# A change to a kernel

A Trainium2 kernel in raw Bass. Each change is traced through the code before it is run; then its result is given, and at the end why.

## The inputs

From the reference program:

~~~python
kernel_name = 'mk_sandwich_d1_jaxref_r4_087db0'
_drawn_inputs = setup_inputs
def setup_inputs(seed: int=0):
    np.random.seed(seed)
    _w = jnp.asarray
    def _L0_attn_setup():
        import jax, jax.numpy as jnp
        import numpy as np
        N_EMBED = 512
        N_HEAD = 16
        HEAD_DIM = N_EMBED // N_HEAD
        def _rotate(x):
            x1, x2 = jnp.split(x, 2, axis=-1)
            return jnp.concatenate((-x2, x1), axis=-1)
        key = jax.random.key(seed)
        k1, k2, k3 = jax.random.split(key, 3)
        B, T = (2, 512)
        x = jax.random.normal(k1, (B, T, N_EMBED), dtype=jnp.float32)
        w_attn = jax.random.normal(k2, ((N_HEAD + 2) * HEAD_DIM, N_EMBED), dtype=jnp.float32) * 0.02
        w_out = jax.random.normal(k3, (N_EMBED, N_EMBED), dtype=jnp.float32) * 0.02
        return {'x': x, 'w_attn': w_attn, 'w_out': w_out}
    _L0_attn_in = _L0_attn_setup()
    def _L0_ffn_setup():
        import jax, jax.numpy as jnp
        import numpy as np
        key = jax.random.key(seed)
        k1, k2, k3, k4 = jax.random.split(key, 4)
        B, S, D_IN, D_OUT = (4, 1024, 512, 512)
        x = jax.random.normal(k1, (B, S, D_IN), dtype=jnp.float32)
        weight = jax.random.normal(k2, (D_OUT, D_IN), dtype=jnp.float32) * 0.02
        scale_weight = jax.random.uniform(k3, (D_OUT,), dtype=jnp.float32, minval=0.5, maxval=1.5)
        bias = jax.random.normal(k4, (D_OUT,), dtype=jnp.float32) * 0.02
        return {'x': x, 'weight': weight, 'scale_weight': scale_weight, 'bias': bias}
    _L0_ffn_in = _L0_ffn_setup()
    _d = {'L0_attn_x': _L0_attn_in['x'], 'L0_attn_w_attn': _L0_attn_in['w_attn'], 'L0_attn_w_out': _L0_attn_in['w_out'], 'L0_ffn_weight': _L0_ffn_in['weight'], 'L0_ffn_scale_weight': _L0_ffn_in['scale_weight'], 'L0_ffn_bias': _L0_ffn_in['bias']}
    _x0 = _d['L0_attn_x']
    _d['L0_attn_x'] = jax.random.normal(jax.random.fold_in(jax.random.key(seed), 1), (1, 2048, 512), dtype=_x0.dtype)
    del _x0
    return _d
def setup_inputs(seed=0):
    import zlib
    import numpy as np
    out = dict(_drawn_inputs(seed))
    spreads = {}
    factors = {}
    for name, (base, spread) in spreads.items():
        noise = np.random.default_rng([zlib.crc32(name.encode()), seed]).standard_normal(out[name].shape)
        drawn = base * np.exp(spread * noise) if base else spread * noise
        out[name] = jnp.asarray(drawn.astype(out[name].dtype))
    for name, factor in factors.items():
        out[name] = (out[name] * factor).astype(out[name].dtype)
    return out
~~~

## The kernel

This version passes the check below. Parts that the changes do not touch are left out, as marked.

~~~python
from contextlib import ExitStack
import concourse.bass as bass
from concourse import mybir
F32 = mybir.dt.float32
F32R = mybir.dt.float32r
ALU = mybir.AluOpType
ACT = mybir.ActivationFunctionType
AX = mybir.AxisListType
P = 128
T = 2048
E = 512
D = 32
H = E // D
QKV = E + 2 * D
KE = E // P
TILES = T // P
QB = 512
NQB = T // QB
UT = QB // P
HG = P // D
NG = NQB * H // HG
KC = T // P
KB = T // QB
QROWS = 3 * D
MROW = QROWS
AROWS = QROWS + 2
SCALE = float(D) ** -0.5
EPS = 1e-5
PV_LAG = 4
PRING = 8
MAXUNITS = HG * UT * KB
MAX_PLAN = [0, 2, 6, 6, 3, 3, 6, 6, 6, 6, 6, 6, 6, 2, 0, 0]
assert sum(MAX_PLAN) == MAXUNITS and len(MAX_PLAN) == KC
TAKE_STEP = PV_LAG
FILLS = 3 * HG
def build(nc, x, w_qkv_t, w_out_t, w_ffn_t, ffn_scale, ffn_bias, cos, sin, eye, out):
    x_t = x.rearrange("b (t p) e -> p (b t) e", p=P)
    out_t = out.rearrange("b (t p) e -> p (b t) e", p=P)
    with ExitStack() as ctx:
        def sb(name, shape, dt=F32):
            return ctx.enter_context(nc.sbuf_tensor(name, shape, dt))
        def psum(name, shape):
            return ctx.enter_context(nc.psum_tensor(name, shape, F32))
        def sem(name):
            return ctx.enter_context(nc.semaphore(name))
        wout = sb("wout", [P, KE, E])
        wffn = sb("wffn", [P, KE, E])
        bias_b = sb("bias_b", [P, E])
# ... lines 49 to 57 left out
        k_op = sb("k_op", [AROWS, T], F32R)
        q_op = sb("q_op", [AROWS, 2, HG, QB], F32R)
        v_sb = sb("v_sb", [P, KC, D])
        probs = sb("probs", [P, PRING, HG * QB])
        pair_sum = sb("pair_sum", [P, 2, HG * QB])
        wqkv = pair_sum[:].rearrange("p b n -> p (b n)")[:, 0:KE * QKV].rearrange("p (k n) -> p k n", k=KE)
        max_part = sb("max_part", [P, HG * UT, KB])
        neg_max = sb("neg_max", [P, HG * UT])
        nm_hi = sb("nm_hi", [HG * UT, P], F32R)
        nm_lo = sb("nm_lo", [HG * UT, P], F32R)
        o_sb = sb("o_sb", [P, QB])
        den_sb = sb("den_sb", [P, QB])
        rden = sb("rden", [P, QB])
        def room(slot, n, size=E):
            return probs[:, slot, 0:n * size].rearrange("p (n e) -> p n e", n=n)
        x_in = [room(0, 4), room(1, 4)]
        xln = room(2, 4)
        xT = room(3, 2)
        q_rot = probs[:, 3, 2 * E:4 * E].rearrange("p (n e) -> p n e", n=2)
        rot_a = room(4, 1, E + D)[:, 0, :]
# ... lines 78 to 81 left out
        yn = probs[:, 2, 0:2 * E].rearrange("p (n e) -> p n e", n=2)
        xl2 = probs[:, 2, 2 * E:4 * E].rearrange("p (n e) -> p n e", n=2)
        x2T = probs[:, 3, 0:2 * E].rearrange("p (n e) -> p n e", n=2)
        zb = probs[:, 3, 2 * E:4 * E].rearrange("p (n e) -> p n e", n=2)
        att_t = room(4, 4)
        zn = probs[:, 5, 0:2 * E].rearrange("p (n e) -> p n e", n=2)
        o_t = probs[:, 5, 2 * E:4 * E].rearrange("p (n e) -> p n e", n=2)
        st_a = sb("st_a", [P, 4, 6])
        mv_a = sb("mv_a", [P, 4, 2])
        sd_a = sb("sd_a", [P, 4])
        rs_a = sb("rs_a", [P, 4])
        st_e = sb("st_e", [P, 3, 6])
        mv_e = sb("mv_e", [P, 3, 2, 2])
        sd_e = sb("sd_e", [P, 3, 2])
        rs_e = sb("rs_e", [P, 3, 2])
        nm_e = sb("nm_e", [P, 2])
        s_ps = psum("s_ps", [P, 2, 2 * QB])
        mx_ps = psum("mx_ps", [P, 2, QB])
        o_ps = psum("o_ps", [P, QB])
        den_ps = psum("den_ps", [P, QB])
        w_loaded = sem("w_loaded")
        t_loaded = sem("t_loaded")
        e_loaded = sem("e_loaded")
        x_loaded = [sem("x_loaded0"), sem("x_loaded1")]
# ... lines 106 to 108 left out
        stats_a = sem("stats_a")
        std_a = sem("std_a")
        normed = sem("normed")
        x_turned = sem("x_turned")
        xT_ready = sem("xT_ready")
        qkv_done = sem("qkv_done")
        v_taken = sem("v_taken")
# ... lines 116 to 120 left out
        mx_done = sem("mx_done")
        mx_reduced = sem("mx_reduced")
# ... lines 123 to 126 left out
        qk_done = sem("qk_done")
        exp_done = sem("exp_done")
# ... lines 129 to 132 left out
        den_taken = sem("den_taken")
# ... lines 134 to 138 left out
        y_stat = sem("y_stat")
# ... lines 140 to 148 left out
        x2_turned = sem("x2_turned")
        x2T_ready = sem("x2T_ready")
        z_done = sem("z_done")
        z_biased = sem("z_biased")
# ... lines 153 to 157 left out
        stored = [sem("stored0"), sem("stored1")]
        def wait(eng, s, n):
            if not isinstance(n, int) or n > 0:
                eng.wait_ge(s, n)
        def span(eng, first, last, end, body):
            for i in range(first):
                body(i)
            with eng.Fori(first, end - last) as i:
                body(i)
            for i in range(end - last, end):
                body(i)
        PAIRS = NG // 2
        SLOT_CHUNKS = NQB + 1
        def has(tile):
            return not isinstance(tile, int) or 0 <= tile < TILES
        block = ctx.enter_context(nc.Block())
        @block.sync
        def _(sp):
# ... lines 176 to 190 left out
            def fill(g, b):
                for h in range(HG):
                    rows = slice(h * D, (h + 1) * D)
                    for at, part in enumerate((q_hi, q_hi, q_lo)):
                        sp.dma_start(q_op[at * D:(at + 1) * D, b, h, :].bitcast(F32),
                                     part[rows, bass.ds(g, 1), :]).then_inc(q_filled[b], 16)
            def fill_max(g, b):
                wait(sp, neg_split, 2 * (g + 1))
                for at, part in enumerate((nm_hi, nm_lo)):
                    sp.dma_start(q_op[MROW + at:MROW + at + 1, b, :, :].rearrange("r h (u q) -> r (h u) q", u=UT)
                                 .bitcast(F32), part[:].bitcast(F32)).then_inc(m_filled, 16)
# ... lines 202 to 205 left out
            def turn(j):
                for b in range(2):
                    g = 2 * j + b
                    if isinstance(g, int) and g + 1 == NG:
                        break
                    wait(sp, qk_done, 2 * KC * g)
                    fill(g + 1, 1 - b)
                    fill_max(g + 1, 1 - b)
            span(sp, 1, 1, PAIRS, turn)
            sp.wait_ge(att_ready, NG)
            sp.wait_ge(pv_done, NG * KC)
            sp.wait_ge(pairs_summed, NG * KC // 2)
            def slots(j):
                for u in range(4):
# ... lines 220 to 233 left out
        def _(pool):
            nc.gpsimd.memset(ones[:], 1.0).then_inc(const_set, 1)
            nc.gpsimd.memset(eps[:], EPS).then_inc(const_set, 1)
            pool.wait_ge(const_set, 2)
            nc.gpsimd.memset(k_op[MROW:MROW + 2, :].bitcast(F32), 1.0).then_inc(const_set, 1)
            pool.wait_ge(e_loaded, 64)
            pool.wait_ge(const_set, 3)
            for k in range(KE):
                nc.gpsimd.tensor_tensor(wffn[:, k, :], wffn[:, k, :], scale_b[:], ALU.mult).then_inc(scaled, 1)
            def turn(j):
                for i in range(KC):
                    n = j * KC + i
                    wait(pool, exp_done, 4 * n + 4)
                    wait(pool, den_done, n - 1)
                    c = 2 * i % PRING
                    nc.gpsimd.tensor_tensor(pair_sum[:, i % 2, :], probs[:, c, :], probs[:, c + 1, :],
                                            ALU.add).then_inc(pairs_summed, 1)
            span(pool, 1, 1, PAIRS, turn)
            def slots(j):
                for u in range(4):
                    s = 4 * j + u
                    if has(s - 1):
                        t, r = s - 1, (u - 1) % 4
                        pool.wait_ge(y_normed, t + 1)
                        pool.wait_ge(xe_loaded[r], 16 * ((j if r < 3 else j - 1) + 1))
                        wait(pool, xl2_ready, t - 3)
                        wait(pool, o_ready, t - 3)
                        nc.gpsimd.tensor_tensor(x1[:, r, :], xe_in[:, r, :], yn[:, (u - 1) % 2, :],
                                                ALU.add).then_inc(x1_ready, 1)
                    if has(s - 4):
                        pool.wait_ge(zn_ready, s - 3)
                        wait(pool, stored[u % 2], 16 * (2 * j - 2 + u // 2))
                        nc.gpsimd.tensor_tensor(o_t[:, u % 2, :], x1[:, u, :], zn[:, u % 2, :],
                                                ALU.add).then_inc(o_ready, 1)
            span(pool, 1, 1, SLOT_CHUNKS, slots)
        @block.scalar
        def _(act):
            act.wait_ge(const_set, 3)
            def chunk(j):
                act.wait_ge(stats_a, j + 1)
                nc.scalar.activation(sd_a[:], mv_a[:, :, 1], ACT.Sqrt, bias=eps[:, 0:1]).then_inc(std_a, 1)
                def take_xT(u):
                    t = 4 * j + u
                    act.wait_ge(x_turned, t + 1)
                    wait(act, qkv_done, t - 1)
                    nc.scalar.activation(xT[:, u % 2, :], mx_ps[:, u % 2, :], ACT.Copy).then_inc(xT_ready, 1)
                def take_v(u):
                    t = 4 * j + u
                    act.wait_ge(qkv_done, t + 1)
                    nc.scalar.activation(v_sb[:, bass.ds(t, 1), :],
                                         s_ps[:, u % 2, E + D:QKV].unsqueeze(1), ACT.Copy).then_inc(v_taken, 1)
                def take_hi(u):
                    t = 4 * j + u
                    act.wait_ge(q_turned, t + 1)
                    nc.scalar.activation(q_hi[:, bass.ds(4 * j, 4), u * P:(u + 1) * P].bitcast(F32R),
                                         o_ps[:].rearrange("p (q n) -> p q n", q=KE), ACT.Copy).then_inc(hi_taken, 1)
                    nc.scalar.activation(k_op[0:QROWS, bass.ds(t * P, P)],
                                         den_ps[0:QROWS, 0:P], ACT.Copy).then_inc(hi_taken, 1)
                take_xT(0)
                take_xT(1)
                take_v(0)
                take_xT(2)
                take_v(1)
                take_hi(0)
                take_xT(3)
                take_v(2)
                take_hi(1)
                take_v(3)
                take_hi(2)
                take_hi(3)
            span(act, 1, 0, NQB, chunk)
            act.wait_ge(lo_taken, 2 * TILES)
            act.wait_ge(q_turned, TILES)
            def turn(j):
                for i in range(2 * KC):
                    b, c = divmod(i, KC)
                    if c == TAKE_STEP and not (isinstance(j, int) and j == 0 and b == 0):
                        act.wait_ge(den_done, (2 * j + b) * KC // 2)
                        wait(act, den_inv, 2 * j + b - 1)
                        nc.scalar.activation(den_sb[:], den_ps[:], ACT.Copy).then_inc(den_taken, 1)
                    n = j * 2 * KC + i
                    for p in range(2):
                        act.wait_ge(qk_done, 2 * n + p + 1)
                        if p == 0:
                            wait(act, pv_done, n - PRING + 1)
                            wait(act, pairs_summed, j * KC + (i // 2 - PRING // 2 + 1))
                        nc.scalar.activation(probs[:, i % PRING, p * 2 * QB:(p + 1) * 2 * QB], s_ps[:, p, :],
                                             ACT.Exp, scale=SCALE).then_inc(exp_done, 1)
            span(act, 1, 1, PAIRS, turn)
            act.wait_ge(den_done, NG * KC // 2)
            act.wait_ge(den_inv, NG - 1)
            nc.scalar.activation(den_sb[:], den_ps[:], ACT.Copy).then_inc(den_taken, 1)
            def std(stat, done, k, t, r):
                act.wait_ge(stat, t + 1)
                nc.scalar.activation(sd_e[:, k, r:r + 1], mv_e[:, k, r, 1:2], ACT.Sqrt,
                                     bias=eps[:, 0:1]).then_inc(done, 1)
            def slots(j):
                for u in range(4):
                    s = 4 * j + u
                    if has(s - 1):
                        std(y_stat, y_std, 0, s - 1, (u - 1) % 2)
                    if has(s - 2):
                        std(x1_stat, x1_std, 1, s - 2, u % 2)
                    if has(s - 3):
                        act.wait_ge(x2_turned, s - 2)
                        wait(act, z_done, s - 4)
                        nc.scalar.activation(x2T[:, (u - 3) % 2, :], mx_ps[:, (u - 3) % 2, :],
                                             ACT.Copy).then_inc(x2T_ready, 1)
                    if has(s - 4):
                        std(z_stat, z_std, 2, s - 4, u % 2)
                    if has(s - 1):
                        act.wait_ge(y_coef, s)
                        wait(act, x1_ready, s - 2)
                        nc.scalar.activation(yn[:, (u - 1) % 2, :], s_ps[:, (u - 1) % 2, 0:E], ACT.Identity,
                                             bias=nm_e[:, (u - 1) % 2:(u - 1) % 2 + 1],
                                             scale=rs_e[:, 0, (u - 1) % 2:(u - 1) % 2 + 1]).then_inc(y_normed, 1)
            span(act, 1, 1, SLOT_CHUNKS, slots)
        @block.vector
        def _(dve):
            dve.wait_ge(t_loaded, 48)
            CHUNK_STEPS = 3 + 1 + 4 * 4
            def chunk_pair(i):
                for b in range(2):
                    j = 2 * i + b
                    own = [CHUNK_STEPS * j]
                    def step(ins):
                        own[0] = own[0] + 1
                        ins.then_inc(dve_step, 1)
                    def settle():
                        dve.wait_ge(dve_step, own[0])
                    dve.wait_ge(x_loaded[b], 16 * (i + 1))
                    for u in range(4):
                        nc.vector.bn_stats(st_a[:, u, :], x_in[b][:, u, :])
                    nc.vector.drain()
                    for u in range(4):
                        ins = nc.vector.bn_aggr(mv_a[:, u, :], st_a[:, u, :])
                        if u < 3:
                            step(ins)
                        else:
                            ins.then_inc(stats_a, 1)
                    dve.wait_ge(std_a, j + 1)
                    step(nc.vector.reciprocal(rs_a[:], sd_a[:]))
                    settle()
                    for u in range(4):
                        wait(dve, x_turned, 4 * j + u - 3)
                        nc.vector.tensor_scalar(xln[:, u, :], x_in[b][:, u, :], mv_a[:, u, 0:1], rs_a[:, u:u + 1],
                                                ALU.subtract, ALU.mult).then_inc(normed, 1)
                    def rotate(u):
                        t = 4 * j + u
                        n = H + 1
                        src = s_ps[:, u % 2, 0:E + D].rearrange("p (h two d) -> p h two d", two=2, d=D // 2)
                        ra = rot_a.rearrange("p (h d) -> p h d", d=D)
                        rb = rot_b.rearrange("p (h two d) -> p h two d", two=2, d=D // 2)
                        cs = cos_sb[:, bass.ds(t, 1), :].to_broadcast([P, n, D])
                        sn = sin_sb[:, bass.ds(t, 1), :]
                        dve.wait_ge(qkv_done, t + 1)
                        dve.wait_ge(v_taken, t + 1)
                        settle()
                        step(nc.vector.tensor_tensor(
                            ra, s_ps[:, u % 2, 0:E + D].rearrange("p (h d) -> p h d", d=D), cs, ALU.mult))
                        for half in range(2):
                            step(nc.vector.tensor_tensor(
                                rb[:, :, half, :], src[:, :, 1 - half, :],
                                sn[:, :, half * D // 2:(half + 1) * D // 2].to_broadcast([P, n, D // 2]), ALU.mult))
                        settle()
                        wait(dve, q_turned, t - 1)
                        step(nc.vector.tensor_tensor(q_rot[:, u % 2, :], rot_a[:, 0:E], rot_b[:, 0:E], ALU.add))
                        nc.vector.tensor_tensor(k3[:, u % 2, :].rearrange("p (n d) -> p n d", n=3),
                                                rot_a[:, E:E + D].unsqueeze(1).to_broadcast([P, 3, D]),
                                                rot_b[:, E:E + D].unsqueeze(1).to_broadcast([P, 3, D]),
                                                ALU.add).then_inc(rotated, 1)
                        settle()
                        dve.wait_ge(rotated, t + 1)
                    def take_lo(u):
                        t = 4 * j + u
                        dve.wait_ge(hi_taken, 2 * t + 2)
                        at = (slice(None), bass.ds(4 * j, 4), slice(u * P, (u + 1) * P))
                        nc.vector.tensor_tensor(q_lo[at].bitcast(F32R), o_ps[:].rearrange("p (q n) -> p q n", q=KE),
                                                q_hi[at], ALU.subtract).then_inc(lo_taken, 1)
                        kl = k_op[D:2 * D, bass.ds(t * P, P)]
                        nc.vector.tensor_tensor(kl, den_ps[D:2 * D, 0:P], kl.bitcast(F32),
                                                ALU.subtract).then_inc(lo_taken, 1)
                    rotate(0)
                    rotate(1)
                    rotate(2)
                    take_lo(0)
                    rotate(3)
                    take_lo(1)
                    take_lo(2)
                    take_lo(3)
            span(dve, 1, 0, NQB // 2, chunk_pair)
            def reduce_units(g, first, count):
                for k in range(first, first + count):
                    n = g * MAXUNITS + k
                    dve.wait_ge(mx_done, n + 1)
                    nc.vector.tensor_reduce(max_part[:, k // KB, k % KB:k % KB + 1], mx_ps[:, k % 2, :], AX.X,
                                            ALU.max).then_inc(mx_reduced, 1)
            def negate(g):
                dve.wait_ge(mx_reduced, (g + 1) * MAXUNITS)
                wait(dve, neg_turned, g)
                nc.vector.tensor_reduce(neg_max[:], max_part[:], AX.X, ALU.max, negate=True).then_inc(neg_ready, 1)
            def split(g):
                dve.wait_ge(neg_turned, g + 1)
# ... lines 437 to 457 left out
            def turn(j):
                for b in range(2):
                    g = 2 * j + b
                    more = not (isinstance(g, int) and g + 1 == NG)
                    before = not (isinstance(g, int) and g == 0)
                    first = 0
                    for c in range(KC):
                        if c == TAKE_STEP and before:
                            take(g - 1)
                        if more:
                            reduce_units(g + 1, first, MAX_PLAN[c])
                            first += MAX_PLAN[c]
                            if MAX_PLAN[c] and first == MAXUNITS:
                                negate(g + 1)
                                split(g + 1)
                        if c == TAKE_STEP and before:
                            invert(g - 1)
                        if c == TAKE_STEP + 1 and before:
                            finish(g - 1)
# ... lines 477 to 480 left out
            def stats(src, k, r, stat, t):
                nc.vector.bn_stats(st_e[:, k, :], src)
                nc.vector.drain()
                nc.vector.bn_aggr(mv_e[:, k, r, :], st_e[:, k, :]).then_inc(stat, 1)
# ... lines 485 to 487 left out
            def slots(j):
                for u in range(4):
                    s = 4 * j + u
                    if has(s - 1):
                        t, r = s - 1, (u - 1) % 2
                        dve.wait_ge(y_done, t + 1)
                        wait(dve, y_normed, t - 1)
                        stats(s_ps[:, r, 0:E], 0, r, y_stat, t)
                    if has(s - 2):
                        t, r = s - 2, u % 2
                        dve.wait_ge(x1_ready, t + 1)
                        wait(dve, xl2_ready, t - 1)
                        stats(x1[:, (u - 2) % 4, :], 1, r, x1_stat, t)
                    if has(s - 4):
                        t, r = s - 4, u % 2
                        dve.wait_ge(z_done, t + 1)
                        wait(dve, zn_ready, t)
                        nc.vector.tensor_tensor(zb[:, r, :], s_ps[:, r, E:2 * E], bias_b[:], ALU.add).then_inc(z_biased, 1)
                        dve.wait_ge(z_biased, t + 1)
                        stats(zb[:, r, :], 2, r, z_stat, t)
                    if has(s - 1):
                        t, r = s - 1, (u - 1) % 2
                        dve.wait_ge(y_std, t + 1)
                        nc.vector.reciprocal(rs_e[:, 0, r:r + 1], sd_e[:, 0, r:r + 1]).then_inc(y_inv, 1)
                        dve.wait_ge(y_inv, t + 1)
                        nc.vector.tensor_scalar(nm_e[:, r:r + 1], mv_e[:, 0, r, 0:1], rs_e[:, 0, r:r + 1], -1.0,
# ... lines 514 to 530 left out
        def _(pe):
            def turn_tile(dst, src):
                for k in range(KE):
                    last = nc.tensor.transpose(dst[:, k * P:(k + 1) * P], src[:, k * P:(k + 1) * P], ident[:])
                return last
            pe.wait_ge(t_loaded, 48)
            pe.wait_ge(w_loaded, 16)
            def chunk(j):
                def turn_x(u):
                    t = 4 * j + u
                    pe.wait_ge(normed, t + 1)
                    wait(pe, xT_ready, t - 1)
                    turn_tile(mx_ps[:, u % 2, :], xln[:, u, :]).then_inc(x_turned, 1)
                def project(u):
                    t = 4 * j + u
                    pe.wait_ge(xT_ready, t + 1)
                    wait(pe, rotated, t - 1)
                    wait(pe, v_taken, t - 1)
                    for cols in (slice(0, E), slice(E, QKV)):
                        for k in range(KE):
                            last = nc.tensor.matmul(s_ps[:, u % 2, cols], xT[:, u % 2, k * P:(k + 1) * P],
                                                    wqkv[:, k, cols], start=(k == 0), stop=(k == KE - 1))
                    last.then_inc(qkv_done, 1)
                def turn_qk(u):
                    t = 4 * j + u
                    pe.wait_ge(rotated, t + 1)
                    wait(pe, lo_taken, 2 * t)
                    turn_tile(o_ps[:], q_rot[:, u % 2, :])
                    nc.tensor.transpose(den_ps[0:QROWS, 0:P], k3[:, u % 2, :], ident[:]).then_inc(q_turned, 1)
                turn_x(0)
                turn_x(1)
                project(0)
                turn_x(2)
                project(1)
                turn_qk(0)
                turn_x(3)
                project(2)
                turn_qk(1)
                project(3)
                turn_qk(2)
                turn_qk(3)
            span(pe, 1, 0, NQB, chunk)
            def max_units(g, b, first, count):
                for k in range(first, first + count):
                    h, u, kb = k // (UT * KB), k // KB % UT, k % KB
                    n = g * MAXUNITS + k
                    wait(pe, mx_reduced, n - 1)
                    nc.tensor.matmul(mx_ps[:, k % 2, :], q_op[0:QROWS, b, h, u * P:(u + 1) * P],
                                     k_op[0:QROWS, kb * QB:(kb + 1) * QB], start=True, stop=True).then_inc(mx_done, 1)
            def turn_max(g):
                pe.wait_ge(neg_ready, g + 1)
                nc.tensor.transpose(mx_ps[0:HG * UT, 0, 0:P], neg_max[:], ident[:]).then_inc(neg_turned, 1)
            def scores(n, b, c, p):
                wait(pe, exp_done, 2 * n + p - 1)
                for h in (2 * p, 2 * p + 1):
                    last = nc.tensor.matmul(s_ps[:, p, (h % 2) * QB:(h % 2 + 1) * QB], k_op[:, c * P:(c + 1) * P],
                                            q_op[:, b, h, :], start=True, stop=True)
                last.then_inc(qk_done, 1)
            def weighted_sum(n, c):
                pe.wait_ge(exp_done, 2 * n + 2)
                for h in range(HG):
                    last = nc.tensor.matmul(o_ps[h * D:(h + 1) * D, :], v_sb[:, c, :],
                                            probs[:, c % PRING, h * QB:(h + 1) * QB],
                                            start=(c == 0), stop=(c == KC - 1))
                last.then_inc(pv_done, 1)
            def total(n, i):
                pe.wait_ge(pairs_summed, n + 1)
                for h in range(HG):
                    last = nc.tensor.matmul(den_ps[h * D:(h + 1) * D, :], ones[:],
                                            pair_sum[:, i % 2, h * QB:(h + 1) * QB],
                                            start=(i == 0), stop=(i == KC // 2 - 1))
                last.then_inc(den_done, 1)
            def lagged(g, c):
                if c == 0:
                    wait(pe, o_taken, g)
                    wait(pe, den_taken, g)
                weighted_sum(g * KC + c, c)
                if c % 2:
                    total(g * (KC // 2) + c // 2, c // 2)
            pe.wait_ge(const_set, 3)
            pe.wait_ge(lo_taken, 2 * TILES)
            pe.wait_ge(hi_taken, 2 * TILES)
            pe.wait_ge(q_filled[0], 16 * FILLS)
            max_units(0, 0, 0, MAXUNITS)
            turn_max(0)
            def turn(j):
                for b in range(2):
                    g = 2 * j + b
                    more = not (isinstance(g, int) and g + 1 == NG)
                    first = 0
                    pe.wait_ge(m_filled, 32 * (g + 1))
                    for c in range(KC):
                        scores(g * KC + c, b, c, 0)
                        count = MAX_PLAN[c] if more else 0
                        if count and first == 0:
                            pe.wait_ge(q_filled[1 - b], 16 * FILLS * (j + 1 + b))
                            pe.wait_ge(neg_split, 2 * (g + 1))
                        max_units(g + 1, 1 - b, first, count // 2)
                        scores(g * KC + c, b, c, 1)
                        max_units(g + 1, 1 - b, first + count // 2, count - count // 2)
                        first += count
                        if count and first == MAXUNITS:
                            turn_max(g + 1)
                        if c >= PV_LAG:
                            lagged(g, c - PV_LAG)
                        elif not (isinstance(g, int) and g == 0):
                            lagged(g - 1, KC + c - PV_LAG)
            span(pe, 1, 1, PAIRS, turn)
            for c in range(KC - PV_LAG, KC):
                lagged(NG - 1, c)
            pe.wait_ge(scaled, KE)
            pe.wait_ge(e_loaded, 64)
            def slots(j):
                for u in range(4):
                    s = 4 * j + u
                    if has(s - 3):
                        t = s - 3
                        pe.wait_ge(xl2_ready, t + 1)
                        wait(pe, x2T_ready, t - 1)
                        turn_tile(mx_ps[:, (u - 3) % 2, :], xl2[:, (u - 3) % 2, :]).then_inc(x2_turned, 1)
                    if has(s):
                        pe.wait_ge(att_loaded[u], 16 * (j + 1))
                        wait(pe, y_normed, s - 1)
                        for k in range(KE):
                            last = nc.tensor.matmul(s_ps[:, u % 2, 0:E], att_t[:, u, k * P:(k + 1) * P],
                                                    wout[:, k, :], start=(k == 0), stop=(k == KE - 1))
                        last.then_inc(y_done, 1)
                    if has(s - 3):
                        t, r = s - 3, (u - 3) % 2
                        pe.wait_ge(x2T_ready, t + 1)
                        wait(pe, z_biased, t - 1)
                        for k in range(KE):
                            last = nc.tensor.matmul(s_ps[:, r, E:2 * E], x2T[:, r, k * P:(k + 1) * P],
                                                    wffn[:, k, :], start=(k == 0), stop=(k == KE - 1))
                        last.then_inc(z_done, 1)
            span(pe, 1, 1, SLOT_CHUNKS, slots)
def kernel(**inputs):
# ... lines 668 to 674 left out
    def by_tile(a):
        return np.ascontiguousarray(a.reshape(TILES, P, D).transpose(1, 0, 2))
# ... lines 677 to 688 left out
    args = [nc.dram_tensor(n, a.shape, mybir.dt.from_np(a.dtype), kind="ExternalInput").ap() for n, a in arrays.items()]
    out = nc.dram_tensor("out", (1, T, E), F32, kind="ExternalOutput").ap()
# ... lines 691 to 694 left out
~~~

## The check

Each version is built for the chip and then run in the instruction-level simulator with its race detector on. The run must end, and the outputs must be finite and agree with the reference within bounds. A version can fail by a data race, a semaphore race, a deadlock, NaN or inf, wrong values, a read of memory that it has not written, or a refusal by the build. The simulator fills memory that was never written with NaN and refuses most reads of bytes that still belong to an earlier tile.

## Change 1, to the kernel above

~~~diff
--- before.py
+++ after.py
@@ -28,8 +28,8 @@
 EPS = 1e-5
 PV_LAG = 4
 PRING = 8
-MAXUNITS = HG * UT * KB
-MAX_PLAN = [0, 2, 6, 6, 3, 3, 6, 6, 6, 6, 6, 6, 6, 2, 0, 0]
+MAXUNITS = HG * UT * KB // 2
+MAX_PLAN = [0, 1, 3, 3, 2, 2, 3, 3, 3, 3, 3, 3, 2, 1, 0, 0]
 assert sum(MAX_PLAN) == MAXUNITS and len(MAX_PLAN) == KC
 TAKE_STEP = PV_LAG
 FILLS = 3 * HG
@@ -61,7 +61,7 @@
         probs = sb("probs", [P, PRING, HG * QB])
         pair_sum = sb("pair_sum", [P, 2, HG * QB])
         wqkv = pair_sum[:].rearrange("p b n -> p (b n)")[:, 0:KE * QKV].rearrange("p (k n) -> p k n", k=KE)
-        max_part = sb("max_part", [P, HG * UT, KB])
+        max_part = sb("max_part", [P, HG * UT, KB // 2])
         neg_max = sb("neg_max", [P, HG * UT])
         nm_hi = sb("nm_hi", [HG * UT, P], F32R)
         nm_lo = sb("nm_lo", [HG * UT, P], F32R)
@@ -71,7 +71,7 @@
         def room(slot, n, size=E):
             return probs[:, slot, 0:n * size].rearrange("p (n e) -> p n e", n=n)
         x_in = [room(0, 4), room(1, 4)]
-        xln = room(2, 4)
+        xln = [room(2, 4), room(6, 4)]
         xT = room(3, 2)
         q_rot = probs[:, 3, 2 * E:4 * E].rearrange("p (n e) -> p n e", n=2)
         rot_a = room(4, 1, E + D)[:, 0, :]
@@ -95,8 +95,8 @@
         sd_e = sb("sd_e", [P, 3, 2])
         rs_e = sb("rs_e", [P, 3, 2])
         nm_e = sb("nm_e", [P, 2])
-        s_ps = psum("s_ps", [P, 2, 2 * QB])
-        mx_ps = psum("mx_ps", [P, 2, QB])
+        s_ps = psum("s_ps", [P, 2, QB])
+        mx_ps = psum("mx_ps", [P, 2, 2 * QB])
         o_ps = psum("o_ps", [P, QB])
         den_ps = psum("den_ps", [P, QB])
         w_loaded = sem("w_loaded")
@@ -162,8 +162,9 @@
         def span(eng, first, last, end, body):
             for i in range(first):
                 body(i)
-            with eng.Fori(first, end - last) as i:
-                body(i)
+            if end - last > first:
+                with eng.Fori(first, end - last) as i:
+                    body(i)
             for i in range(end - last, end):
                 body(i)
         PAIRS = NG // 2
@@ -208,7 +209,7 @@
                     g = 2 * j + b
                     if isinstance(g, int) and g + 1 == NG:
                         break
-                    wait(sp, qk_done, 2 * KC * g)
+                    wait(sp, qk_done, HG * KC * g)
                     fill(g + 1, 1 - b)
                     fill_max(g + 1, 1 - b)
             span(sp, 1, 1, PAIRS, turn)
@@ -243,7 +244,7 @@
             def turn(j):
                 for i in range(KC):
                     n = j * KC + i
-                    wait(pool, exp_done, 4 * n + 4)
+                    wait(pool, exp_done, 2 * HG * (n + 1))
                     wait(pool, den_done, n - 1)
                     c = 2 * i % PRING
                     nc.gpsimd.tensor_tensor(pair_sum[:, i % 2, :], probs[:, c, :], probs[:, c + 1, :],
@@ -269,19 +270,20 @@
         @block.scalar
         def _(act):
             act.wait_ge(const_set, 3)
-            def chunk(j):
+            def deviation(j):
                 act.wait_ge(stats_a, j + 1)
                 nc.scalar.activation(sd_a[:], mv_a[:, :, 1], ACT.Sqrt, bias=eps[:, 0:1]).then_inc(std_a, 1)
+            def chunk(j):
                 def take_xT(u):
                     t = 4 * j + u
                     act.wait_ge(x_turned, t + 1)
                     wait(act, qkv_done, t - 1)
-                    nc.scalar.activation(xT[:, u % 2, :], mx_ps[:, u % 2, :], ACT.Copy).then_inc(xT_ready, 1)
+                    nc.scalar.activation(xT[:, u % 2, :], s_ps[:, u % 2, :], ACT.Copy).then_inc(xT_ready, 1)
                 def take_v(u):
                     t = 4 * j + u
                     act.wait_ge(qkv_done, t + 1)
                     nc.scalar.activation(v_sb[:, bass.ds(t, 1), :],
-                                         s_ps[:, u % 2, E + D:QKV].unsqueeze(1), ACT.Copy).then_inc(v_taken, 1)
+                                         mx_ps[:, u % 2, E + D:QKV].unsqueeze(1), ACT.Copy).then_inc(v_taken, 1)
                 def take_hi(u):
                     t = 4 * j + u
                     act.wait_ge(q_turned, t + 1)
@@ -295,13 +297,16 @@
                 take_xT(2)
                 take_v(1)
                 take_hi(0)
+                if not (isinstance(j, int) and j == NQB - 1):
+                    deviation(j + 1)
                 take_xT(3)
                 take_v(2)
                 take_hi(1)
                 take_v(3)
                 take_hi(2)
                 take_hi(3)
-            span(act, 1, 0, NQB, chunk)
+            deviation(0)
+            span(act, 1, 1, NQB, chunk)
             act.wait_ge(lo_taken, 2 * TILES)
             act.wait_ge(q_turned, TILES)
             def turn(j):
@@ -312,12 +317,12 @@
                         wait(act, den_inv, 2 * j + b - 1)
                         nc.scalar.activation(den_sb[:], den_ps[:], ACT.Copy).then_inc(den_taken, 1)
                     n = j * 2 * KC + i
-                    for p in range(2):
-                        act.wait_ge(qk_done, 2 * n + p + 1)
-                        if p == 0:
+                    for h in range(HG):
+                        act.wait_ge(qk_done, HG * n + h + 1)
+                        if h == 0:
                             wait(act, pv_done, n - PRING + 1)
                             wait(act, pairs_summed, j * KC + (i // 2 - PRING // 2 + 1))
-                        nc.scalar.activation(probs[:, i % PRING, p * 2 * QB:(p + 1) * 2 * QB], s_ps[:, p, :],
+                        nc.scalar.activation(probs[:, i % PRING, h * QB:(h + 1) * QB], s_ps[:, h % 2, :],
                                              ACT.Exp, scale=SCALE).then_inc(exp_done, 1)
             span(act, 1, 1, PAIRS, turn)
             act.wait_ge(den_done, NG * KC // 2)
@@ -337,51 +342,53 @@
                     if has(s - 3):
                         act.wait_ge(x2_turned, s - 2)
                         wait(act, z_done, s - 4)
-                        nc.scalar.activation(x2T[:, (u - 3) % 2, :], mx_ps[:, (u - 3) % 2, :],
+                        nc.scalar.activation(x2T[:, (u - 3) % 2, :], s_ps[:, (u - 3) % 2, :],
                                              ACT.Copy).then_inc(x2T_ready, 1)
                     if has(s - 4):
                         std(z_stat, z_std, 2, s - 4, u % 2)
                     if has(s - 1):
                         act.wait_ge(y_coef, s)
                         wait(act, x1_ready, s - 2)
-                        nc.scalar.activation(yn[:, (u - 1) % 2, :], s_ps[:, (u - 1) % 2, 0:E], ACT.Identity,
+                        nc.scalar.activation(yn[:, (u - 1) % 2, :], mx_ps[:, (u - 1) % 2, 0:E], ACT.Identity,
                                              bias=nm_e[:, (u - 1) % 2:(u - 1) % 2 + 1],
                                              scale=rs_e[:, 0, (u - 1) % 2:(u - 1) % 2 + 1]).then_inc(y_normed, 1)
             span(act, 1, 1, SLOT_CHUNKS, slots)
         @block.vector
         def _(dve):
             dve.wait_ge(t_loaded, 48)
-            CHUNK_STEPS = 3 + 1 + 4 * 4
+            NORM_STEPS = 3 + 1
+            CHUNK_STEPS = NORM_STEPS + 4 * 4
             def chunk_pair(i):
                 for b in range(2):
                     j = 2 * i + b
-                    own = [CHUNK_STEPS * j]
+                    own = [0 if isinstance(j, int) and j == 0 else CHUNK_STEPS * j + NORM_STEPS]
                     def step(ins):
                         own[0] = own[0] + 1
                         ins.then_inc(dve_step, 1)
                     def settle():
                         dve.wait_ge(dve_step, own[0])
-                    dve.wait_ge(x_loaded[b], 16 * (i + 1))
-                    for u in range(4):
-                        nc.vector.bn_stats(st_a[:, u, :], x_in[b][:, u, :])
-                    nc.vector.drain()
-                    for u in range(4):
-                        ins = nc.vector.bn_aggr(mv_a[:, u, :], st_a[:, u, :])
-                        if u < 3:
-                            step(ins)
-                        else:
-                            ins.then_inc(stats_a, 1)
-                    dve.wait_ge(std_a, j + 1)
-                    step(nc.vector.reciprocal(rs_a[:], sd_a[:]))
-                    settle()
-                    for u in range(4):
-                        wait(dve, x_turned, 4 * j + u - 3)
-                        nc.vector.tensor_scalar(xln[:, u, :], x_in[b][:, u, :], mv_a[:, u, 0:1], rs_a[:, u:u + 1],
-                                                ALU.subtract, ALU.mult).then_inc(normed, 1)
+                    def normalise(i, b):
+                        dve.wait_ge(x_loaded[b], 16 * (i + 1))
+                        for u in range(4):
+                            nc.vector.bn_stats(st_a[:, u, :], x_in[b][:, u, :])
+                        nc.vector.drain()
+                        for u in range(4):
+                            ins = nc.vector.bn_aggr(mv_a[:, u, :], st_a[:, u, :])
+                            if u < 3:
+                                step(ins)
+                            else:
+                                ins.then_inc(stats_a, 1)
+                        dve.wait_ge(std_a, 2 * i + b + 1)
+                        step(nc.vector.reciprocal(rs_a[:], sd_a[:]))
+                        settle()
+                        wait(dve, x_turned, 4 * (2 * i + b) - 4)
+                        for u in range(4):
+                            nc.vector.tensor_scalar(xln[b][:, u, :], x_in[b][:, u, :], mv_a[:, u, 0:1],
+                                                    rs_a[:, u:u + 1], ALU.subtract, ALU.mult).then_inc(normed, 1)
                     def rotate(u):
                         t = 4 * j + u
                         n = H + 1
-                        src = s_ps[:, u % 2, 0:E + D].rearrange("p (h two d) -> p h two d", two=2, d=D // 2)
+                        src = mx_ps[:, u % 2, 0:E + D].rearrange("p (h two d) -> p h two d", two=2, d=D // 2)
                         ra = rot_a.rearrange("p (h d) -> p h d", d=D)
                         rb = rot_b.rearrange("p (h two d) -> p h two d", two=2, d=D // 2)
                         cs = cos_sb[:, bass.ds(t, 1), :].to_broadcast([P, n, D])
@@ -390,7 +397,7 @@
                         dve.wait_ge(v_taken, t + 1)
                         settle()
                         step(nc.vector.tensor_tensor(
-                            ra, s_ps[:, u % 2, 0:E + D].rearrange("p (h d) -> p h d", d=D), cs, ALU.mult))
+                            ra, mx_ps[:, u % 2, 0:E + D].rearrange("p (h d) -> p h d", d=D), cs, ALU.mult))
                         for half in range(2):
                             step(nc.vector.tensor_tensor(
                                 rb[:, :, half, :], src[:, :, 1 - half, :],
@@ -413,20 +420,24 @@
                         kl = k_op[D:2 * D, bass.ds(t * P, P)]
                         nc.vector.tensor_tensor(kl, den_ps[D:2 * D, 0:P], kl.bitcast(F32),
                                                 ALU.subtract).then_inc(lo_taken, 1)
+                    if isinstance(i, int) and j == 0:
+                        normalise(0, 0)
                     rotate(0)
                     rotate(1)
+                    if not (isinstance(i, int) and j == NQB - 1):
+                        normalise(i + b, 1 - b)
                     rotate(2)
                     take_lo(0)
                     rotate(3)
                     take_lo(1)
                     take_lo(2)
                     take_lo(3)
-            span(dve, 1, 0, NQB // 2, chunk_pair)
+            span(dve, 1, 1, NQB // 2, chunk_pair)
             def reduce_units(g, first, count):
                 for k in range(first, first + count):
                     n = g * MAXUNITS + k
                     dve.wait_ge(mx_done, n + 1)
-                    nc.vector.tensor_reduce(max_part[:, k // KB, k % KB:k % KB + 1], mx_ps[:, k % 2, :], AX.X,
+                    nc.vector.tensor_reduce(max_part[:, k // 2, k % 2:k % 2 + 1], mx_ps[:, k % 2, :], AX.X,
                                             ALU.max).then_inc(mx_reduced, 1)
             def negate(g):
                 dve.wait_ge(mx_reduced, (g + 1) * MAXUNITS)
@@ -492,7 +503,7 @@
                         t, r = s - 1, (u - 1) % 2
                         dve.wait_ge(y_done, t + 1)
                         wait(dve, y_normed, t - 1)
-                        stats(s_ps[:, r, 0:E], 0, r, y_stat, t)
+                        stats(mx_ps[:, r, 0:E], 0, r, y_stat, t)
                     if has(s - 2):
                         t, r = s - 2, u % 2
                         dve.wait_ge(x1_ready, t + 1)
@@ -502,7 +513,7 @@
                         t, r = s - 4, u % 2
                         dve.wait_ge(z_done, t + 1)
                         wait(dve, zn_ready, t)
-                        nc.vector.tensor_tensor(zb[:, r, :], s_ps[:, r, E:2 * E], bias_b[:], ALU.add).then_inc(z_biased, 1)
+                        nc.vector.tensor_tensor(zb[:, r, :], mx_ps[:, r, E:2 * E], bias_b[:], ALU.add).then_inc(z_biased, 1)
                         dve.wait_ge(z_biased, t + 1)
                         stats(zb[:, r, :], 2, r, z_stat, t)
                     if has(s - 1):
@@ -535,12 +546,12 @@
                 return last
             pe.wait_ge(t_loaded, 48)
             pe.wait_ge(w_loaded, 16)
-            def chunk(j):
+            def chunk(j, b):
                 def turn_x(u):
                     t = 4 * j + u
                     pe.wait_ge(normed, t + 1)
                     wait(pe, xT_ready, t - 1)
-                    turn_tile(mx_ps[:, u % 2, :], xln[:, u, :]).then_inc(x_turned, 1)
+                    turn_tile(s_ps[:, u % 2, :], xln[b][:, u, :]).then_inc(x_turned, 1)
                 def project(u):
                     t = 4 * j + u
                     pe.wait_ge(xT_ready, t + 1)
@@ -548,7 +559,7 @@
                     wait(pe, v_taken, t - 1)
                     for cols in (slice(0, E), slice(E, QKV)):
                         for k in range(KE):
-                            last = nc.tensor.matmul(s_ps[:, u % 2, cols], xT[:, u % 2, k * P:(k + 1) * P],
+                            last = nc.tensor.matmul(mx_ps[:, u % 2, cols], xT[:, u % 2, k * P:(k + 1) * P],
                                                     wqkv[:, k, cols], start=(k == 0), stop=(k == KE - 1))
                     last.then_inc(qkv_done, 1)
                 def turn_qk(u):
@@ -569,25 +580,30 @@
                 project(3)
                 turn_qk(2)
                 turn_qk(3)
-            span(pe, 1, 0, NQB, chunk)
-            def max_units(g, b, first, count):
-                for k in range(first, first + count):
-                    h, u, kb = k // (UT * KB), k // KB % UT, k % KB
-                    n = g * MAXUNITS + k
-                    wait(pe, mx_reduced, n - 1)
-                    nc.tensor.matmul(mx_ps[:, k % 2, :], q_op[0:QROWS, b, h, u * P:(u + 1) * P],
-                                     k_op[0:QROWS, kb * QB:(kb + 1) * QB], start=True, stop=True).then_inc(mx_done, 1)
+            def chunk_pair(i):
+                for b in range(2):
+                    chunk(2 * i + b, b)
+            span(pe, 1, 0, NQB // 2, chunk_pair)
+            def max_half(g, b, k2):
+                k, half = divmod(k2, 2)
+                h, u, kb = k // (2 * UT), k // 2 % UT, k % 2
+                if half == 0:
+                    wait(pe, mx_reduced, g * MAXUNITS + k - 1)
+                keys = (kb * 2 + half) * QB
+                mm = nc.tensor.matmul(mx_ps[:, k % 2, half * QB:(half + 1) * QB],
+                                      q_op[0:QROWS, b, h, u * P:(u + 1) * P], k_op[0:QROWS, keys:keys + QB],
+                                      start=True, stop=True)
+                if half == 1:
+                    mm.then_inc(mx_done, 1)
             def turn_max(g):
                 pe.wait_ge(neg_ready, g + 1)
                 nc.tensor.transpose(mx_ps[0:HG * UT, 0, 0:P], neg_max[:], ident[:]).then_inc(neg_turned, 1)
-            def scores(n, b, c, p):
-                wait(pe, exp_done, 2 * n + p - 1)
-                for h in (2 * p, 2 * p + 1):
-                    last = nc.tensor.matmul(s_ps[:, p, (h % 2) * QB:(h % 2 + 1) * QB], k_op[:, c * P:(c + 1) * P],
-                                            q_op[:, b, h, :], start=True, stop=True)
-                last.then_inc(qk_done, 1)
+            def scores(n, b, c, h):
+                wait(pe, exp_done, HG * n + h - 1)
+                nc.tensor.matmul(s_ps[:, h % 2, :], k_op[:, c * P:(c + 1) * P], q_op[:, b, h, :],
+                                 start=True, stop=True).then_inc(qk_done, 1)
             def weighted_sum(n, c):
-                pe.wait_ge(exp_done, 2 * n + 2)
+                pe.wait_ge(exp_done, HG * (n + 1))
                 for h in range(HG):
                     last = nc.tensor.matmul(o_ps[h * D:(h + 1) * D, :], v_sb[:, c, :],
                                             probs[:, c % PRING, h * QB:(h + 1) * QB],
@@ -603,15 +619,18 @@
             def lagged(g, c):
                 if c == 0:
                     wait(pe, o_taken, g)
-                    wait(pe, den_taken, g)
                 weighted_sum(g * KC + c, c)
+            def lagged_total(g, c):
                 if c % 2:
+                    if c == 1:
+                        wait(pe, den_taken, g)
                     total(g * (KC // 2) + c // 2, c // 2)
             pe.wait_ge(const_set, 3)
             pe.wait_ge(lo_taken, 2 * TILES)
             pe.wait_ge(hi_taken, 2 * TILES)
             pe.wait_ge(q_filled[0], 16 * FILLS)
-            max_units(0, 0, 0, MAXUNITS)
+            for k2 in range(2 * MAXUNITS):
+                max_half(0, 0, k2)
             turn_max(0)
             def turn(j):
                 for b in range(2):
@@ -620,21 +639,28 @@
                     first = 0
                     pe.wait_ge(m_filled, 32 * (g + 1))
                     for c in range(KC):
-                        scores(g * KC + c, b, c, 0)
-                        count = MAX_PLAN[c] if more else 0
+                        count = 2 * MAX_PLAN[c] if more else 0
                         if count and first == 0:
                             pe.wait_ge(q_filled[1 - b], 16 * FILLS * (j + 1 + b))
                             pe.wait_ge(neg_split, 2 * (g + 1))
-                        max_units(g + 1, 1 - b, first, count // 2)
-                        scores(g * KC + c, b, c, 1)
-                        max_units(g + 1, 1 - b, first + count // 2, count - count // 2)
-                        first += count
-                        if count and first == MAXUNITS:
+                        if c >= PV_LAG:
+                            late = (g, c - PV_LAG)
+                        else:
+                            late = (g - 1, KC + c - PV_LAG) if not (isinstance(g, int) and g == 0) else None
+                        given = 0
+                        for at in range(HG + 2):
+                            if at < HG:
+                                scores(g * KC + c, b, c, at)
+                            elif late and at == HG:
+                                lagged(*late)
+                            elif late:
+                                lagged_total(*late)
+                            for _ in range(count * (at + 1) // (HG + 2) - given):
+                                max_half(g + 1, 1 - b, first)
+                                first += 1
+                            given = count * (at + 1) // (HG + 2)
+                        if count and first == 2 * MAXUNITS:
                             turn_max(g + 1)
-                        if c >= PV_LAG:
-                            lagged(g, c - PV_LAG)
-                        elif not (isinstance(g, int) and g == 0):
-                            lagged(g - 1, KC + c - PV_LAG)
             span(pe, 1, 1, PAIRS, turn)
             for c in range(KC - PV_LAG, KC):
                 lagged(NG - 1, c)
@@ -647,12 +673,12 @@
                         t = s - 3
                         pe.wait_ge(xl2_ready, t + 1)
                         wait(pe, x2T_ready, t - 1)
-                        turn_tile(mx_ps[:, (u - 3) % 2, :], xl2[:, (u - 3) % 2, :]).then_inc(x2_turned, 1)
+                        turn_tile(s_ps[:, (u - 3) % 2, :], xl2[:, (u - 3) % 2, :]).then_inc(x2_turned, 1)
                     if has(s):
                         pe.wait_ge(att_loaded[u], 16 * (j + 1))
                         wait(pe, y_normed, s - 1)
                         for k in range(KE):
-                            last = nc.tensor.matmul(s_ps[:, u % 2, 0:E], att_t[:, u, k * P:(k + 1) * P],
+                            last = nc.tensor.matmul(mx_ps[:, u % 2, 0:E], att_t[:, u, k * P:(k + 1) * P],
                                                     wout[:, k, :], start=(k == 0), stop=(k == KE - 1))
                         last.then_inc(y_done, 1)
                     if has(s - 3):
@@ -660,7 +686,7 @@
                         pe.wait_ge(x2T_ready, t + 1)
                         wait(pe, z_biased, t - 1)
                         for k in range(KE):
-                            last = nc.tensor.matmul(s_ps[:, r, E:2 * E], x2T[:, r, k * P:(k + 1) * P],
+                            last = nc.tensor.matmul(mx_ps[:, r, E:2 * E], x2T[:, r, k * P:(k + 1) * P],
                                                     wffn[:, k, :], start=(k == 0), stop=(k == KE - 1))
                         last.then_inc(z_done, 1)
             span(pe, 1, 1, SLOT_CHUNKS, slots)
~~~

### Trace

1. The diff, hunk by hunk.
   - Constants: MAXUNITS goes 64 to 32, with a new MAX_PLAN.
   - `max_part` becomes [P,16,2]. `xln` becomes two rooms, probs slots 2 and 6.
   - `s_ps` shrinks to [P,2,512] and `mx_ps` grows to [P,2,1024].
   - `span` skips an empty Fori.
   - The SP wait on `qk_done` becomes HG*KC*g. The Pool wait on `exp_done` becomes 2*HG*(n+1).
   - ACT: `deviation` is split out of `chunk`; transposes are read from s_ps and projections from mx_ps; Exp runs per head.
   - DVE: `normalise` runs a chunk ahead, `own` starts at a new value, and the sources are swapped.
   - PE: `chunk_pair`, `max_half` and per-head `scores`. `lagged` is split into `lagged` and `lagged_total`, and the turn interleaves them.
   - Epilogue: s_ps and mx_ps swap roles.

2. PSUM space. s_ps takes 2*512*4 = 4 KiB, two banks. mx_ps takes 8 KiB, four banks. o_ps and den_ps take one each, for eight in all. Every matmul output is at most 512 columns inside one bank: `project` writes 0:512 and 512:576, and `max_half` writes `half * QB:(half + 1) * QB`. No bank is crossed.

3. Does the plan still sum to MAXUNITS? 0+1+3+3+2+2 = 11, six threes make 29, and 2+1 make 32. The assertion holds. Unit k covers h = k//8, u = k//2%4, kb = k%2, so k//2 = 4h+u is the row of `max_part`, and the two halves cover keys (2kb+half)*512. All 2048 keys are covered by two units.

4. First phase, `dve_step`. At j=0 `own` begins at 0. `normalise` adds 3+1, two rotates add 8, `normalise(0, 1)` adds 4, and two more rotates add 8, giving 24. At j=1 `own` begins at 20*1+4 = 24, which agrees. At j=3 it begins at 64 and adds 16, ending at 80. The settle values are exact.

5. Can the early normalise deadlock? DVE in `normalise` for chunk 1 waits std_a >= 2. ACT reaches `deviation(1)` after `take_hi(0)`, which needs q_turned 1. PE issues `turn_qk(0)` after `project(1)`, and that needs only xT_ready 2 and rotated 1. Rotates 0 and 1 precede the normalise on DVE, so ACT gets there. For chunk 2, x_turned >= 4 is the last read of xln[0] in chunk 0; PE met it in chunk 0. Chunk 3 asks for 8. The buffer choice `xln[b]` matches on PE, since `chunk(2 * i + b, b)`.

6. Is xln[1] in slot 6 free in this phase? x_in holds 0 and 1, xT and q_rot hold 3, and rot_a holds 4. The places of rot_b and k3 are in lines left out, so this stays open and nothing is charged to it.

7. The swap in the projection. `project(u)` writes mx_ps[u%2] after rotated >= t-1 and v_taken >= t-1, so both readers of tile t-2 are done. `turn_x` writes s_ps[u%2] after xT_ready >= t-1, which covers the only reader. The attention phase starts behind lo_taken and hi_taken at 32, so the old contents are spent.

8. Per-head scores. `scores` at index 4n+h waits exp_done >= 4n+h-1, so index 4n+h-2, the last user of s_ps[h%2], has been read. ACT waits qk_done >= 4n+h+1. Pool at n=0 waits exp_done 8, two slots of four heads. `weighted_sum` waits 4(n+1). SP waits 64g, all scores of group g-1. These agree.

9. Max units inside a turn. Unit k in bank pair k%2 waits mx_reduced >= g*32+k-1, so unit k-2 has been reduced. `turn_max` follows neg_ready, and the next group's first unit follows neg_split. At c=4, DVE has reduced 0+1+3+3 = 7 units before `take`. PE's units 7 and 8 need at most 7 reduced before o_taken matters, so there is no cycle there.

10. Denominator order. The wait on den_taken moves from c == 0 to c == 1 in `lagged_total`; den_ps is first written there, by `total(g*8, 0)`. ACT copies den_ps at i%16 == 4 after den_done g*8, and the eighth total of group g-1 is issued at PE step c=3, with `late = (g - 1, KC + c - PV_LAG)` = (g-1, 15). PE asks for den_taken at c=5. The middle groups work.

11. Who issues the totals of the last group? NG = 4*16//4 = 16. Inside turn, group 15 at c = 4..15 calls `lagged_total(15, 0..11)`, which issues totals for odd c: 1, 3, 5, 7, 9, 11, six of them. The steps c = 12..15 belong to the tail after span:
   `for c in range(KC - PV_LAG, KC):` / `lagged(NG - 1, c)`.
   Formerly `lagged` contained `if c % 2: total(...)`, so the tail issued the totals at c = 13 and 15. The new `lagged` ends at `weighted_sum`, and the tail is an unchanged context line. No `lagged_total(NG - 1, c)` follows it, and the unprinted lines between this hunk and the next match the old text: `pe.wait_ge(scaled, KE)` and the head of `slots`. Old 647 maps to new 673, offset 26, the same as at the end of this hunk (old 641 to new 667), so nothing was added between.

12. Count of `den_done`. Groups 0 to 14 give 15*8 = 120 and group 15 gives 6, so 126. `total` is the only incrementer in the printed PE code. ACT, after its turns, executes `act.wait_ge(den_done, NG * KC // 2)`, that is 128, which never arrives. Does anything earlier need more than 126? Pool's largest n is 127, and it waits den_done >= 126, so it passes; pairs_summed reaches 128 and SP's wait on it passes. ACT's wait for group 15 at c=4 is 15*8 = 120, so that passes too. Only the final wait starves.

13. Consequence elsewhere. ACT issues no last `den_taken` and never enters its `slots`. PE enters `slots` and stalls, since `y_normed` comes from ACT; SP's stores depend on later steps. No engine left running issues `total`, so the run cannot end.

14. The epilogue swap, briefly: y in mx_ps[:, r, 0:512] and z in mx_ps[:, r, 512:1024] are separate banks, and x2 turns use s_ps. This is consistent, though not reached in full.

15. Weighing. Waits and counters in the projection and the attention groups close. The missing two totals are certain on every schedule: den_done stops at 126 against a wait for 128. The unseen slot placement in step 6 is only a possibility. The forecast is a hang at ACT's last denominator copy.

Verdict before the run: it deadlocks (chance of passing: 3 in 100).

### Result

The version deadlocked.

~~~text
DeadlockException: Deadlock detected!
simulate(): machine quiescent with 37 timeline(s) still parked — deadlock:
  The program has branches, so an instruction said to be still to come may never run.
  Core 0: ACT is stuck at I-2305 (EventSemaphore, just before kernel.py:330): den_done (Sem131) is 126 and must be >= 128. Everything found on this core that adds to it has run; PE I-6652 (Matmult, kernel.py:615) is the last in program order.
  Core 0: PE is stuck at I-6676 (Matmult, kernel.py:681): att_loaded0 (Sem140) is 0 and must be >= 16. SP I-253 (DMACopy, kernel.py:227) would a
~~~

## Trying a fix

Steps 11 and 12 found this: ACT's `den_done` stands at 126 against 128, two short, and PE's park at `att_loaded0` follows; the message is cut at SP. The repair must issue group 15's totals for c = 13 and 15, in the tail beside `lagged`.

~~~diff
--- before.py
+++ after.py
@@ -665,4 +665,5 @@
             for c in range(KC - PV_LAG, KC):
                 lagged(NG - 1, c)
+                lagged_total(NG - 1, c)
             pe.wait_ge(scaled, KE)
             pe.wait_ge(e_loaded, 64)
~~~

The tail now adds totals 126 and 127, so `den_done` reaches 128, the last accumulation gets its `stop`, and ACT makes its final copy. Pool has no need of the new totals, and `pairs_summed` reaches 128, so neither waits in a circle. The den_taken wait is not repeated, since c starts at 12. The risk is the epilogue, whose swapped PSUM roles ran only in part, and left-out lines there; its printed waits agree, so a pass is likely. Chance of passing: 88 in 100.

The patched version passed the check.

The run confirms that the two tail totals were all that was missing. They cure the fault and give up no part of the change; the patched version was not run on a chip. Calling `total` directly in the tail would also do. The forecast's "ran only in part" is false of the epilogue: PE had parked before its first `y_done` matmul. The cause's "follows" for `att_loaded0` rests on left-out lines, the SP loads and the increments of `att_ready` among them.

## Why change 1 failed

The deciding rule, from the code and message, is that a `wait_ge` can pass only if enough increments are issued. Before the change the tail was safe because `total` sat inside `lagged`, so every call of the helper with an odd `c` brought the increment along. The Trainium skill's page on debugging hangs lists unsatisfiable semaphore waits as a cause, so a chip would hang too (not run).

The trace in hindsight. The forecast was right, and steps 11 and 12 decided it. Step 13 has one false reason: "PE enters `slots` and stalls, since `y_normed` comes from ACT". PE parks on `att_loaded0`, and its first `y_normed` wait would be for s - 1 = -1, which `wait` skips. Step 12 says of `pairs_summed` that "SP's wait on it passes"; the count does suffice, but in the failing run SP likely never reaches that wait, since `sp.wait_ge(att_ready, NG)` stands before it. Step 6 rested on left-out lines and charged nothing. Step 9 named `take`, whose body is left out. The failing run reached the wait before the last denominator copy, so no earlier wait of ACT deadlocked. The patched version ran to its end and passed, the swapped epilogue included, and it keeps the rest of the change.

To carry over. When a helper that increments a semaphore is split in two, list every call site, the drain after the loop included, and recount the increments against each wait on it, the final one included.
